# Tail of the attention kernel: last two value steps split by query half over the two pv banks, with the tail matmuls rebanked and reordered

A Trainium2 kernel in raw Bass, reviewed for correctness before it was run.

## The reference

~~~python
import numpy as np
import jax
import jax.numpy as jnp
def _softmax(x, axis=-1):
    return jax.nn.softmax(x, axis=axis)
def _gelu(x):
    return jax.nn.gelu(x, approximate=True)
def _silu(x):
    return jax.nn.silu(x)
def _sigmoid(x):
    return jax.nn.sigmoid(x)
def _layernorm(x, axis=-1, eps=1e-05):
    m = jnp.mean(x, axis=axis, keepdims=True)
    v = jnp.var(x, axis=axis, keepdims=True)
    return (x - m) / jnp.sqrt(v + eps)
def _scatter_add(tgt, idx, src, axis=0):
    return tgt.at[idx].add(src)
def _segment_sum(src, seg, n):
    return jax.ops.segment_sum(src, seg, n)
kernel_name = 'mk_seq_preln_d1_jaxref_r8_bb622b'
def setup_inputs(seed: int=0):
    np.random.seed(seed)
    _w = jnp.asarray
    def _L0_attn_setup():
        import jax, jax.numpy as jnp
        import numpy as np
        B, S, D, H = (4, 256, 128, 16)
        HD = D // H
        LN_EPS = 1e-05
        KERN_EPS = 1e-06
        def kernel_func(q, k):
            scores = jnp.einsum('bhqd,bhkd->bhqk', q, k) / jnp.sqrt(jnp.asarray(HD, q.dtype))
            w = jax.nn.relu(scores)
            return w / (jnp.sum(w, axis=-1, keepdims=True) + KERN_EPS)
        key = jax.random.key(seed)
        k1, k2, k3 = jax.random.split(key, 3)
        scale = 1.0 / np.sqrt(D)
        return {'x': jax.random.normal(k1, (B, S, D), dtype=jnp.float32), 'w_qkv': jax.random.normal(k2, (D, 3 * D), dtype=jnp.float32) * scale, 'w_out': jax.random.normal(k3, (D, D), dtype=jnp.float32) * scale, 'b_out': jnp.zeros((D,), dtype=jnp.float32), 'gamma': jnp.ones((D,), dtype=jnp.float32), 'beta': jnp.zeros((D,), dtype=jnp.float32)}
    _L0_attn_in = _L0_attn_setup()
    def _L0_ffn_setup():
        import jax, jax.numpy as jnp
        import numpy as np
        INPUT_SIZE = 128
        OUTPUT_SIZE = 128
        key = jax.random.key(seed)
        kx, kt, kp, ktn, kpn = jax.random.split(key, 5)
        x = jax.random.normal(kx, (8, 256, INPUT_SIZE), dtype=jnp.float32)
        theta = jax.random.normal(kt, (INPUT_SIZE, OUTPUT_SIZE), dtype=jnp.float32) * 0.02
        phi = jax.random.normal(kp, (INPUT_SIZE, OUTPUT_SIZE), dtype=jnp.float32) * 0.02
        theta_noise = jax.random.normal(ktn, (INPUT_SIZE, OUTPUT_SIZE), dtype=jnp.float32) * 0.01
        phi_noise = jax.random.normal(kpn, (INPUT_SIZE, OUTPUT_SIZE), dtype=jnp.float32) * 0.01
        return {'x': x, 'theta': theta, 'phi': phi, 'theta_noise': theta_noise, 'phi_noise': phi_noise}
    _L0_ffn_in = _L0_ffn_setup()
    _d = {'L0_attn_x': _L0_attn_in['x'], 'L0_attn_w_qkv': _L0_attn_in['w_qkv'], 'L0_attn_w_out': _L0_attn_in['w_out'], 'L0_attn_b_out': _L0_attn_in['b_out'], 'L0_attn_gamma': _L0_attn_in['gamma'], 'L0_attn_beta': _L0_attn_in['beta'], 'L0_ffn_theta': _L0_ffn_in['theta'], 'L0_ffn_phi': _L0_ffn_in['phi'], 'L0_ffn_theta_noise': _L0_ffn_in['theta_noise'], 'L0_ffn_phi_noise': _L0_ffn_in['phi_noise']}
    _x0 = _d['L0_attn_x']
    _d['L0_attn_x'] = jax.random.normal(jax.random.fold_in(jax.random.key(seed), 1), (1, 2048, 128), dtype=_x0.dtype)
    del _x0
    return _d
def reference(L0_attn_x, L0_attn_w_qkv, L0_attn_w_out, L0_attn_b_out, L0_attn_gamma, L0_attn_beta, L0_ffn_theta, L0_ffn_phi, L0_ffn_theta_noise, L0_ffn_phi_noise):
    def _L0_attn_ref(x, w_qkv, w_out, b_out, gamma, beta):
        import jax, jax.numpy as jnp
        import numpy as np
        B, S, D, H = (4, 256, 128, 16)
        HD = D // H
        LN_EPS = 1e-05
        KERN_EPS = 1e-06
        def kernel_func(q, k):
            scores = jnp.einsum('bhqd,bhkd->bhqk', q, k) / jnp.sqrt(jnp.asarray(HD, q.dtype))
            w = jax.nn.relu(scores)
            return w / (jnp.sum(w, axis=-1, keepdims=True) + KERN_EPS)
        Bx, Sx, _ = x.shape
        qkv = (x @ w_qkv).reshape(Bx, Sx, H, 3 * HD)
        q, k, v = jnp.split(qkv, 3, axis=-1)
        q = q.transpose(0, 2, 1, 3)
        k = k.transpose(0, 2, 1, 3)
        v = v.transpose(0, 2, 1, 3)
        attn = kernel_func(q, k)
        out = jnp.einsum('bhqk,bhkd->bhqd', attn, v)
        out = out.transpose(0, 2, 1, 3).reshape(Bx, Sx, D)
        out = out @ w_out + b_out
        y = x + out
        mu = jnp.mean(y, axis=-1, keepdims=True)
        var = jnp.var(y, axis=-1, keepdims=True)
        return (y - mu) * jax.lax.rsqrt(var + LN_EPS) * gamma + beta
    def _L0_ffn_ref(x, theta, phi, theta_noise, phi_noise):
        import jax, jax.numpy as jnp
        import numpy as np
        INPUT_SIZE = 128
        OUTPUT_SIZE = 128
        real = jnp.einsum('bti,io->bto', x, jnp.cos(theta + theta_noise))
        imag = jnp.einsum('bti,io->bto', x, jnp.sin(phi + phi_noise))
        return jnp.sqrt(real * real + imag * imag)
    x = L0_attn_x
    x = x + _L0_attn_ref(_layernorm(x, axis=-1), L0_attn_w_qkv, L0_attn_w_out, L0_attn_b_out, L0_attn_gamma, L0_attn_beta)
    x = x + _L0_ffn_ref(_layernorm(x, axis=-1), L0_ffn_theta, L0_ffn_phi, L0_ffn_theta_noise, L0_ffn_phi_noise)
    return x
_drawn_inputs = setup_inputs
def setup_inputs(seed=0):
    import zlib
    import numpy as np
    out = dict(_drawn_inputs(seed))
    spreads = {'L0_attn_b_out': (0.0, 0.1), 'L0_attn_gamma': (1.0, 0.2), 'L0_attn_beta': (0.0, 0.1)}
    factors = {'L0_ffn_theta': 8.0, 'L0_ffn_theta_noise': 8.0}
    for name, (base, spread) in spreads.items():
        noise = np.random.default_rng([zlib.crc32(name.encode()), seed]).standard_normal(out[name].shape)
        drawn = base * np.exp(spread * noise) if base else spread * noise
        out[name] = jnp.asarray(drawn.astype(out[name].dtype))
    for name, factor in factors.items():
        out[name] = (out[name] * factor).astype(out[name].dtype)
    return out
~~~

## The kernel before

This version passed the check below.

Parts that the change does not touch are left out, as marked.

~~~python
import math
from contextlib import ExitStack
import concourse.bass as bass
from concourse import mybir
F32 = mybir.dt.float32
F32R = mybir.dt.float32r
ALU = mybir.AluOpType
ACT = mybir.ActivationFunctionType
P = 128
S, D, H = 2048, 128, 16
HD = D // H
NT = S // P
TPC = 4
NC = NT // TPC
CW = TPC * P
G = 4
HPG = H // G
VW = 32
STEPS = G * NT
W_STEPS = 4
WARM_UP = 12
PSUM_PAIRS = 3
LAG = 2
FIRST_BOTH_LATE = ((1, 11, 13, 15), (3, 8, 10, 12, 14), (0, 3, 8, 12), (3, 8, 11, 13))
BOTH_LATE = ((3, 7, 11, 13, 15), (3, 5, 7, 9, 11, 15), (3, 7, 11, 15), (3, 7, 11, 15))
LN_EPS = 1e-5
DEN_EPS = 1e-6 * math.sqrt(HD)
TWO_PI = 2 * math.pi
ROUND = 1.5 * 2.0**23
TWO_PI_PARTS = (6.28125, 0.0019340515136718750, TWO_PI - 6.28125 - 0.0019340515136718750)
PI_BELOW = 3.1415925
NORM_SEQ = 2
POST_SEQ = 7
# ... lines 34 to 44 left out
def block_kernel(nc, x, w_qkv, w_out, b_out, gamma, beta, theta, phi, theta_noise, phi_noise, out):
# ... lines 46 to 48 left out
    with ctx:
        def sb(name, shape, dt=F32):
            return ctx.enter_context(nc.sbuf_tensor(name, shape, dt))
        def sem(name):
            return ctx.enter_context(nc.semaphore(name))
# ... lines 54 to 81 left out
        pv_dram = nc.dram_tensor("pv_dram", [G, HPG, VW, CW], F32).ap()
        inverse_dram = nc.dram_tensor("inverse_dram", [H, CW], F32).ap()
# ... lines 84 to 111 left out
        sc = [ctx.enter_context(nc.psum_tensor(f"sc{i}", [P, 2, CW], F32)) for i in range(PSUM_PAIRS)]
        pv = [ctx.enter_context(nc.psum_tensor(f"pv{i}", [P, CW], F32)) for i in range(2)]
# ... lines 114 to 118 left out
        x_second = sem("x_second")
        w_rep_ready = sem("w_rep_ready")
        rows_own = sem("rows_own")
        xn_tile = sem("xn_tile")
        rep_done = sem("rep_done")
        k_head_ready = sem("k_head_ready")
        q_head_ready = sem("q_head_ready")
        rep_ready = sem("rep_ready")
        wqkv_loaded = sem("wqkv_loaded")
        consts_loaded = sem("consts_loaded")
        angles_loaded = sem("angles_loaded")
        ident_zero = sem("ident_zero")
        ident_ready = sem("ident_ready")
        w3_ready = sem("w3_ready")
        v_pad = sem("v_pad")
        ln_own = sem("ln_own")
        var_ready = sem("var_ready")
        rstd_ready = sem("rstd_ready")
        centred = sem("centred")
        xn_ready = sem("xn_ready")
        xT_done = sem("xT_done")
        xT_ready = sem("xT_ready")
        k_done = sem("k_done")
        q_done = sem("q_done")
        v_done = sem("v_done")
        k_hi_ready = sem("k_hi_ready")
        k_lo_ready = sem("k_lo_ready")
        q_hi_ready = sem("q_hi_ready")
        q_lo_ready = sem("q_lo_ready")
        v_ready = sem("v_ready")
        k0_loaded = [None] + [sem(f"k0_loaded{c}") for c in range(1, NC)]
        k_loaded = [None] + [sem(f"k_loaded{g}") for g in range(1, G)]
        q_loaded = [sem(f"q_loaded{g}") for g in range(G)]
        x_centred = sem("x_centred")
        xb_ready = sem("xb_ready")
        trig_own = sem("trig_own")
        angles_ready = sem("angles_ready")
        averager_ready = sem("averager_ready")
        trig_done = sem("trig_done")
        means_done = sem("means_done")
        ffn_w_ready = sem("ffn_w_ready")
        scores = [sem("scores_act"), sem("scores_dve")]
        relu = [sem("relu_act"), sem("relu_dve")]
        pv_done = sem("pv_done")
        pv_out = sem("pv_out")
        pvT_done = sem("pvT_done")
        pv_saved = sem("pv_saved")
        raw_loaded = sem("raw_loaded")
        sums_loaded = sem("sums_loaded")
        inverse_own = sem("inverse_own")
        inverse_ready = sem("inverse_ready")
        inverse_saved = sem("inverse_saved")
        scale_loaded = sem("scale_loaded")
        oT_three = sem("oT_three")
        o_zero = sem("o_zero")
        norm_own = sem("norm_own")
        normed = sem("normed")
        oT_done = sem("oT_done")
        oT_ready = sem("oT_ready")
        proj_done = sem("proj_done")
        y_ready = sem("y_ready")
        post_own = [sem("post_own0"), sem("post_own1")]
        iv_ready = [sem("iv_ready0"), sem("iv_ready1")]
        rs_ready = sem("rs_ready")
        x1_ready = sem("x1_ready")
        mean_back = sem("mean_back")
        x1T_done = sem("x1T_done")
        x1T_ready = sem("x1T_ready")
        ffn_done = sem("ffn_done")
        sq_ready = sem("sq_ready")
        sum_ready = sem("sum_ready")
        mag_ready = sem("mag_ready")
        x2_ready = sem("x2_ready")
        stored = sem("stored")
        means_own = sem("means_own")
        means_ready = sem("means_ready")
        wout_centred = sem("wout_centred")
        bias_centred = sem("bias_centred")
        x_tail_centred = sem("x_tail_centred")
        tail_ready = sem("tail_ready")
        scaled_done = sem("scaled_done")
        eps_ready = sem("eps_ready")
        tail_var = sem("tail_var")
        tail_std = sem("tail_std")
        tail_own = [sem("tail_own0"), sem("tail_own1")]
        def k_turn(c):
            return (4, 1, 2, 3)[c]
        def chunk(c):
            return bass.ds(c * TPC, TPC)
        class Part:
            def __init__(self, j, half=None):
# ... lines 210 to 220 left out
            def sl(self):
                return slice(self.lo, self.lo + self.tiles)
            def cols(self):
                return slice(self.lo * P, (self.lo + self.tiles) * P)
            def all(self):
                return range(self.lo, self.lo + self.tiles)
            def rows(self):
                return bass.ds(self.j * TPC + self.lo, self.tiles)
            def pieces(self):
                if self.half is None:
                    return [(2 * self.j + i, range(2 * i, 2 * i + 2), pv[1]) for i in range(2)]
                return [(2 * (self.j + self.half) + i, range(self.lo + i, self.lo + i + 1), bank)
                        for i, bank in enumerate((self.o_bank, self.y_bank))]
        def pair_bank(c, s, late):
            return (2 * (STEPS * c + s) + late) % PSUM_PAIRS
        def act_takes_both(c, s):
# ... lines 237 to 239 left out
        with nc.Block() as block:
            @block.sync
            def _(sp):
# ... lines 243 to 256 left out
                def store(part):
                    sp.wait_ge(x2_ready, part.n + 1 if part.half is None else part.j + 2 * part.half + 2)
                    sp.dma_start(out_v[:, part.rows(), :], x2[:, part.sl(), :]).then_inc(stored, 16)
                def save_values(c, g):
                    m = G * c + g
                    sp.wait_ge(pv_out, m + 1)
                    if g == 0 and c > 0:
                        sp.wait_ge(raw_loaded, 16 * c)
                        sp.wait_ge(sums_loaded, 16 * c)
                    sp.dma_start(pv_dram[g].rearrange("i v q -> (i v) q"), pv_sb[:, :]).then_inc(pv_saved, 16)
                def scale_values(c, groups):
                    heads = HPG * groups
# ... lines 269 to 279 left out
                    sp.dma_start(o_scale[0:HD * heads, :], inverse_dram[0:heads].unsqueeze(1).to_broadcast(
                        [heads, HD, CW])).then_inc(scale_loaded, 16)
                def next_queries(c, g):
                    if c == 0:
                        sp.wait_ge(q_lo_ready, c + 2)
                    for s in scores:
                        sp.wait_ge(s, STEPS * c + NT * (g + 1))
                    replicate_q(c + 1, g)
                sp.dma_start(x_sb[:, 0:2, :], x_v[:, 0:2, :]).then_inc(x_loaded[0], 16)
# ... lines 289 to 321 left out
            def _(pool):
# ... lines 323 to 326 left out
                def pad_v(g):
                    heads = slice(HPG * g, HPG * (g + 1))
                    nc.gpsimd.memset(v_sb[:, :, heads, HD + 1:VW], 0.0).then_inc(v_pad, 1)
                    nc.gpsimd.memset(v_sb[:, :, heads, HD:HD + 1], 1.0).then_inc(v_pad, 1)
                pad_v(0)
                pool.wait_ge(wqkv_loaded, 16)
                for n in (1, 0):
                    src = wqkv_sb[:, :].rearrange("p (h c d) -> p c h d", h=H, c=3)[:, n, 0:HPG]
                    nc.gpsimd.tensor_copy(w_rep[:, n, :].rearrange("p (h d j) -> p h d j", h=HPG, j=4),
                                          src.unsqueeze(3).to_broadcast([P, HPG, HD, 4])).then_inc(w_rep_ready, 1)
                for n in range(3):
                    src = wqkv_sb[:, :].rearrange("p (h c d) -> p c h d", h=H, c=3)[:, n]
# ... lines 339 to 355 left out
                nc.gpsimd.memset(averager[:, :], 1 / D).then_inc(averager_ready, 1)
                nc.gpsimd.memset(o_sb[:, :, 0:(G - 1) * HPG * HD], 0.0).then_inc(o_zero, 1)
                pool.wait_ge(xn_ready, NC - 1)
                pool.wait_ge(xn_tile, TPC)
# ... lines 360 to 364 left out
                for c in range(NC):
                    if c < NC - 1:
                        nc.gpsimd.tensor_tensor(xn[:, chunk(c), :], xn[:, chunk(c), :], row(bout_b, TPC),
                                                ALU.add).then_inc(xb_ready, 1)
                    pool.wait_ge(x_centred, c + 1)
                    nc.gpsimd.tensor_tensor(x_sb[:, chunk(c), :], x_sb[:, chunk(c), :], row(beta_b, TPC),
                                            ALU.add).then_inc(xb_ready, 1)
                def scale_o(c, groups):
                    rows = slice(0, HPG * HD * groups)
# ... lines 374 to 377 left out
                    nc.gpsimd.tensor_tensor(oT[rows, :], o_raw[rows, :], o_scale[rows, :],
                                            ALU.mult).then_inc(oT_ready if groups == G else oT_three, 1)
                def mean_again(part):
                    pool.wait_ge(x1_ready, part.n + 1)
                    nc.gpsimd.tensor_tensor(x2[:, part.sl(), :], x1[:, part.sl(), :],
                                            mv[:, part.rows(), 0:1].to_broadcast([P, part.tiles, D]),
                                            ALU.add).then_inc(mean_back, 1)
                def finish(part):
                    mean_again(part)
                    for n, tiles, _ in part.pieces():
                        sl = slice(tiles.start, tiles.stop)
                        pool.wait_ge(sq_ready, n + 1)
                        nc.gpsimd.tensor_tensor(mag[:, sl, :], sq[:, sl, 0, :], sq[:, sl, 1, :],
                                                ALU.add).then_inc(sum_ready, 1)
                    pool.wait_ge(mag_ready, 2 * part.n + 2)
                    pool.wait_ge(mean_back, part.n + 1)
                    nc.gpsimd.tensor_tensor(x2[:, :, :], x2[:, :, :], mag[:, :, :], ALU.add).then_inc(x2_ready, 1)
                def centred_tail():
                    last = chunk(NC - 1)
# ... lines 397 to 405 left out
                    nc.gpsimd.tensor_tensor(x_tail[:, 0, :, :], xn[:, last, :], row(bias_tail, TPC),
                                            ALU.add).then_inc(x_tail_centred, 1)
                    pool.wait_ge(x_tail_centred, 1)
                    nc.gpsimd.tensor_tensor(x_tail[:, 1, :, :], x_tail[:, 0, :, :], row(gamma_b, TPC),
# ... lines 410 to 425 left out
            def _(act):
# ... lines 427 to 429 left out
                def take_xT(c):
                    act.wait_ge(xT_done, c + 2)
                    nc.scalar.copy(xT[:, c * CW:(c + 1) * CW], xT_bank[c]).then_inc(xT_ready, 1)
                def take_k(c):
                    act.wait_ge(k_done, k_turn(c))
                    nc.scalar.copy(k_hi[:, c * CW:(c + 1) * CW], k_bank[c]).then_inc(k_hi_ready, 1)
                def take_q(c):
                    act.wait_ge(q_done, c + 1)
                    nc.scalar.copy(q_hi[:, c * CW:(c + 1) * CW], q_bank[c]).then_inc(q_hi_ready, 1)
                def take_v(c):
                    act.wait_ge(v_done, c + 1)
# ... lines 441 to 447 left out
                for half in range(2):
                    act.wait_ge(xT_done, half + 1)
                    cols = slice(half * 2 * P, (half + 1) * 2 * P)
                    nc.scalar.copy(xT[:, cols], xT_bank[0][:, half, 0:2 * P]).then_inc(xT_ready, 1)
                root(1)
                take_head(k_head, sc[1][:, 0, :], 0, k_head_ready)
# ... lines 454 to 457 left out
                def relu_step(c, s):
                    early, late = sc[pair_bank(c, s, 0)], sc[pair_bank(c, s, 1)]
                    act.wait_ge(scores[0], STEPS * c + s + 1)
                    nc.scalar.activation(w_buf[:, s % W_STEPS, 0, :], early[:, 0, :], ACT.Relu).then_inc(relu[0], 1)
                    act.wait_ge(scores[1], STEPS * c + s + 1)
                    n = 2 if act_takes_both(c, s) else 1
                    nc.scalar.activation(w_buf[:, s % W_STEPS, 2:2 + n, :], late[:, 0:n, :],
                                         ACT.Relu).then_inc(relu[0], 1)
                def take_pv(m, bank):
                    act.wait_ge(pv_done, m + 1)
                    act.wait_ge(pv_saved, 16 * m)
                    nc.scalar.copy(pv_sb[:, :], bank[:, :]).then_inc(pv_out, 1)
                def trig():
                    act.wait_ge(angles_ready, 1)
# ... lines 472 to 479 left out
                def post_root(part):
                    act.wait_ge(iv_ready[0], part.n + 1)
                    nc.scalar.activation(rs_p[:, part.sl()], iv_p[:, 0, part.sl()], ACT.Sqrt).then_inc(rs_ready, 1)
                def take_x1T(part):
                    act.wait_ge(x1T_done, part.n + 1)
                    nc.scalar.copy(x1T[:, part.cols()], part.x1_bank[:, 0:part.tiles * P]).then_inc(x1T_ready, 1)
                def square(part, i):
                    n, tiles, bank = part.pieces()[i]
                    act.wait_ge(ffn_done, n + 1)
                    nc.scalar.activation(sq[:, tiles.start:tiles.stop, :, :].rearrange("p t c d -> p (t c d)"),
                                         bank[:, 0:len(tiles) * 2 * D], ACT.Square).then_inc(sq_ready, 1)
                def magnitude(part, i):
                    n, tiles, _ = part.pieces()[i]
# ... lines 493 to 520 left out
                halves = [Part(NC - 1, 0), Part(NC - 1, 1)]
                act.wait_ge(pv_done, G * NC)
                act.wait_ge(pv_saved, 16 * (G * NC - 1))
                for part in halves:
                    nc.scalar.copy(pv_sb[:, part.cols()], pv[1][:, part.cols()]).then_inc(pv_out, 1)
                def tail_root(part):
                    act.wait_ge(tail_var, part.half + 1)
# ... lines 528 to 538 left out
            def _(dve):
# ... lines 540 to 559 left out
                def normalise_x(c):
                    dve.wait_ge(rstd_ready, c + 1)
                    for t in range(c * TPC, (c + 1) * TPC):
                        nc.vector.tensor_scalar(xn[:, t, :], x_sb[:, t, :], mv[:, t, 0:1], rstd[:, t:t + 1],
                                                ALU.subtract, ALU.mult).then_inc(xn_tile, 1)
                def low_part(lo, hi, hi_ready, lo_ready, c, bank, turn):
                    cols = slice(c * CW, (c + 1) * CW)
                    dve.wait_ge(hi_ready, turn)
# ... lines 568 to 571 left out
                def take_q(c):
                    low_part(q_lo, q_hi, q_hi_ready, q_lo_ready, c, q_bank[c], c + 1)
                def low_rows_of(out, head, bank, n, ready):
                    dve.wait_ge(ready, 1)
                    nc.vector.scalar_tensor_tensor(out=out, in0=head[:, :].bitcast(F32), scalar=low_rows[:, n:n + 1],
                                                   in1=bank, op0=ALU.mult, op1=ALU.add).then_inc(rep_ready, 1)
                statistics(0)
                normalise_x(0)
# ... lines 580 to 583 left out
                def relu_step(c, s):
                    early, late = sc[pair_bank(c, s, 0)], sc[pair_bank(c, s, 1)]
                    both = act_takes_both(c, s)
                    dve.wait_ge(scores[0], STEPS * c + s + 1)
                    nc.vector.tensor_scalar(w_buf[:, s % W_STEPS, 1, :], early[:, 1, :],
                                            0.0, None, ALU.max).then_inc(relu[1], 2 if both else 1)
                    if not both:
                        dve.wait_ge(scores[1], STEPS * c + s + 1)
                        nc.vector.tensor_scalar(w_buf[:, s % W_STEPS, 3, :], late[:, 1, :],
                                                0.0, None, ALU.max).then_inc(relu[1], 1)
                def normalise(half, bank, tiles):
                    own = Own(dve, norm_own, NORM_SEQ * half)
                    n = tiles.stop - tiles.start
# ... lines 597 to 632 left out
                def residual(part):
                    dve.wait_ge(proj_done, part.n + 1)
                    nc.vector.tensor_tensor(
                        y[:, part.sl(), :],
                        part.y_bank[:, 0:part.tiles * P].rearrange("p (t d) -> p t d", t=part.tiles),
                        xn[:, part.rows(), :], ALU.add).then_inc(y_ready, 1)
                    dve.wait_ge(y_ready, part.n + 1)
                def post_stats(part, src):
# ... lines 641 to 666 left out
                def centre_ffn_w():
                    dve.wait_ge(means_done, 1)
                    both = ffn_w[:, :, :].rearrange("p c d -> p (c d)")
                    nc.vector.tensor_tensor(both, both, pv[0][:, 0:2 * D], ALU.subtract).then_inc(ffn_w_ready, 1)
                def start_chain(part):
                    part.chain = Own(dve, *part.own)
# ... lines 673 to 680 left out
                            ((3, 15), lambda: dve.wait_ge(x2_ready, part.n + 1))]
                def run_pass(c, hooks):
                    for g in range(G):
                        for k in range(NT):
                            relu_step(c, NT * g + k)
                            for at, hook in hooks:
                                if at == (g, k):
                                    hook()
                trig = Own(dve, trig_own)
                run_pass(0, [((0, 0), lambda: take_k(1)), ((0, 1), lambda: statistics(3)),
                             ((0, 3), lambda: take_k(2)), ((0, 5), lambda: take_k(3)),
                             ((0, 6), lambda: take_k(0)), ((0, 7), lambda: take_q(0)),
                             ((1, 8), lambda: take_q(1)), ((2, 8), lambda: take_q(2)),
                             ((3, 8), lambda: take_q(3)), ((3, 13), centre_ffn_w)]
                         + [((1 + n // 8, 9 + n % 8 if n < 7 else n - 7), part)
                            for n, part in enumerate(trig_angles(trig))])
                dve.wait_ge(xb_ready, 2 * NC - 1)
                dve.wait_ge(consts_loaded, 64)
                def tail_means():
                    own = Own(dve, means_own)
                    nc.vector.tensor_reduce(row_means[:, 0:1], wout_sb[:, :], mybir.AxisListType.X, ALU.add)
                    own(nc.vector.tensor_reduce(row_means[:, 1:2], bout_b[:, :], mybir.AxisListType.X, ALU.add))
                    nc.vector.tensor_scalar_mul(row_means[:, :], row_means[:, :], 1 / D).then_inc(means_ready, 1)
                for c in range(1, NC):
                    run_pass(c, after_pass(c - 1) + ([((2, 4), tail_means)] if c == 1 else [])
                             + ([((3, 7), lambda: invert_sums(NC - 1, G - 1))] if c == NC - 1 else []))
                halves = [start_chain(Part(NC - 1, 0)), start_chain(Part(NC - 1, 1))]
                own = [Own(dve, tail_own[0]), Own(dve, tail_own[1])]
                def tail_stats(part):
                    dve.wait_ge(proj_done, part.n + 1)
                    for n, t in enumerate(part.all()):
                        last = nc.vector.bn_stats(stats_p[:, t, :], part.y_bank[:, n * P:(n + 1) * P])
                    own[part.half](last)
                def tail_variance(part):
                    for t in part.all():
                        last = nc.vector.bn_aggr(mv_p[:, t, :], stats_p[:, t, :])
                    last.then_inc(tail_var, 1)
                def tail_inverse(part):
                    dve.wait_ge(tail_std, part.half + 1)
                    own[part.half].later(nc.vector.reciprocal(rs_p[:, part.sl()], std_p[:, part.sl()]))
                def tail_x1(part):
                    dve.wait_ge(scaled_done, part.half + 1)
                    own[part.half].wait()
                    for n, t in enumerate(part.all()):
                        last = nc.vector.scalar_tensor_tensor(
                            out=x1[:, t, :], in0=pv[part.half][:, n * P:(n + 1) * P], scalar=rs_p[:, t:t + 1],
                            in1=x_sb[:, bass.ds(part.j * TPC + t, 1), :].rearrange("p o d -> p (o d)"),
                            op0=ALU.mult, op1=ALU.add)
                    last.then_inc(x1_ready, 1)
                    dve.wait_ge(x1_ready, part.n + 1)
                def tail_sum(part, i):
                    n, (t,), _ = part.pieces()[i]
                    dve.wait_ge(sq_ready, n + 1)
                    nc.vector.tensor_tensor(mag[:, t, :], sq[:, t, 0, :], sq[:, t, 1, :],
                                            ALU.add).then_inc(sum_ready, 1)
                def tail_finish(part, i):
                    n, (t,), _ = part.pieces()[i]
                    if i == 0:
                        dve.wait_ge(mean_back, part.n + 1)
                    dve.wait_ge(mag_ready, n + 1)
                    nc.vector.tensor_tensor(x2[:, t, :], x2[:, t, :], mag[:, t, :], ALU.add).then_inc(x2_ready, 1)
                for part in halves:
                    normalise(part.half, part.pv_bank, part.sl())
                first, second = halves
                tail_stats(first)
                tail_variance(first)
                tail_stats(second)
                tail_inverse(first)
                tail_variance(second)
                tail_x1(first)
                tail_inverse(second)
                tail_x1(second)
                for stage in (lambda p: post_stats(p, x1), lambda p: post_inverse(p, 1)):
                    for part in halves:
                        stage(part)
                dve.wait_ge(x2_ready, NC - 1)
                for stage in (tail_sum, tail_finish):
                    for part in halves:
                        stage(part, 0)
                        stage(part, 1)
            @block.tensor
            def _(pe):
                def transpose_first():
                    for t in range(TPC):
                        pe.wait_ge(xn_tile, t + 1)
                        last = nc.tensor.transpose(xT_bank[0][:, t // 2, t % 2 * P:(t % 2 + 1) * P], xn[:, t, :], ident[:, :])
                        if t % 2:
                            last.then_inc(xT_done, 1)
                def project_rep(n, bank):
                    pe.wait_ge(w_rep_ready, 2 - n)
                    nc.tensor.matmul(bank, w_rep[:, n, :], xT[:, 0:CW], start=True,
                                     stop=True).then_inc(rep_done, 1)
                def transpose_x(c):
                    pe.wait_ge(xn_ready, c)
                    if c == 2:
                        pe.wait_ge(xT_ready, 3)
                    elif c == 3:
                        pe.wait_ge(k_hi_ready, k_turn(2))
                        pe.wait_ge(k_lo_ready, k_turn(2))
                    for t in range(TPC):
                        last = nc.tensor.transpose(xT_bank[c][:, t * P:(t + 1) * P], xn[:, c * TPC + t, :],
                                                   ident[:, :])
                    last.then_inc(xT_done, 1)
                def project_k(c):
                    pe.wait_ge(xT_ready, c + 2)
                    if c == 2:
                        pe.wait_ge(v_ready, 2)
# ... lines 788 to 792 left out
                def project_q(c):
                    if c > 0:
                        pe.wait_ge(pv_out, c)
                    else:
                        pe.wait_ge(k_hi_ready, NC)
# ... lines 798 to 800 left out
                def project_v(c):
# ... lines 802 to 812 left out
                    last.then_inc(v_done, 1)
                def warm_up(n, bank):
                    for _ in range(n):
                        nc.tensor.matmul(bank[:, 0:P], ident[:, :], ident[:, :], start=True, stop=True)
# ... lines 817 to 825 left out
                def score_step(c, s):
                    g, k = divmod(s, NT)
                    first = c == 0
                    if k == 0:
                        if first and g == 0:
                            pe.wait_ge(rep_ready, 2)
                        else:
                            pe.wait_ge(q_loaded[g], 64 * (c + 1) - (64 if g == 0 else 0))
                    if first and g == 0 and k % TPC == 0 and k > 0:
                        pe.wait_ge(k0_loaded[k // TPC], 64)
                    if first and g > 0 and k == 0:
                        pe.wait_ge(k_loaded[g], 64)
                    for half in range(2):
# ... lines 839 to 853 left out
                        last.then_inc(scores[half], 1)
                def value_step(c, s):
                    g, k = divmod(s, NT)
                    first = c == 0
                    bank = pv[g % 2]
                    for r in relu:
                        pe.wait_ge(r, 2 * (STEPS * c + s) + 2)
                    if k == 0:
                        if first:
                            pe.wait_ge(v_pad, 2 * (g + 1))
                        if not first or g >= 2:
                            pe.wait_ge(pv_out, G * c + g - 1)
                        if first and g == 1:
                            pe.wait_ge(v_ready, NC)
# ... lines 868 to 885 left out
                    if k == NT - 1:
                        last.then_inc(pv_done, 1)
                def transpose_tiles(bank, src, tiles, done):
                    for n, t in enumerate(tiles):
                        last = nc.tensor.transpose(bank[:, n * P:(n + 1) * P], src(t), ident[:, :])
                    last.then_inc(done, 1)
                def transpose_pv(half, bank, tiles):
                    pe.wait_ge(pv_out, G * NC + half)
                    transpose_tiles(bank, lambda t: pv_sb[:, t * P:(t + 1) * P], tiles, pvT_done)
                def transpose_o(part):
# ... lines 896 to 898 left out
                def project_out(part):
                    pe.wait_ge(oT_ready, part.n + 1)
                    if part.half is None:
                        pe.wait_ge(pv_out, G * (part.j + 1))
                    else:
                        pe.wait_ge(oT_three, 1)
# ... lines 905 to 908 left out
                def transpose_x1(part):
                    pe.wait_ge(x1_ready, part.n + 1)
                    if part.half is None:
                        pe.wait_ge(pv_out, G * part.j + G + 1)
                    transpose_tiles(part.x1_bank, lambda t: x1[:, t, :], part.all(), x1T_done)
                def ffn_means():
# ... lines 915 to 917 left out
                    pe.wait_ge(q_lo_ready, NC)
                    nc.tensor.matmul(pv[0][:, 0:2 * D], averager[:, :], ffn_w[:, :, :].rearrange("p c d -> p (c d)"),
                                     start=True, stop=True).then_inc(means_done, 1)
                def ffn(part, i):
                    n, tiles, bank = part.pieces()[i]
                    if i == 0:
                        pe.wait_ge(x1T_ready, part.n + 1)
                        if part.half is None:
                            pe.wait_ge(pv_out, G * part.j + G + 2)
                    elif part.half is None:
                        pe.wait_ge(sq_ready, n)
                    for m, t in enumerate(tiles):
                        last = nc.tensor.matmul(bank[:, m * 2 * D:(m + 1) * 2 * D], x1T[:, t * P:(t + 1) * P],
                                                ffn_w[:, :, :].rearrange("p c d -> p (c d)"), start=True, stop=True)
                    last.then_inc(ffn_done, 1)
                def after_pass(j):
                    part = Part(j)
                    return [((0, 12), lambda: project_out(part)),
                            ((1, 11), lambda: transpose_x1(part)), ((2, 4), lambda: ffn(part, 0)),
                            ((2, 8), lambda: ffn(part, 1))]
                def run_pass(c, hooks):
                    for s in range(STEPS):
                        score_step(c, s)
                        if s < LAG and c > 0:
                            value_step(c - 1, STEPS - LAG + s)
                        if s == 0:
                            if c == 0:
                                project_k(1)
                            continue
                        g, k = divmod(s - 1, NT)
                        for at, hook in hooks:
                            if at == (g, k):
                                hook()
                        if s >= LAG:
                            value_step(c, s - LAG)
                run_pass(0, [((0, 0), lambda: transpose_x(2)), ((0, 1), lambda: project_v(1)),
                             ((0, 2), lambda: project_k(2)), ((0, 3), lambda: transpose_x(3)),
                             ((0, 4), lambda: project_k(3)), ((0, 5), lambda: project_k(0)),
                             ((0, 6), lambda: project_q(0)), ((0, 7), lambda: project_v(2)),
                             ((0, 9), lambda: project_v(3))]
                         + [((c, 7), lambda c=c: project_q(c)) for c in range(1, NC)] + [((3, 11), ffn_means)])
                pe.wait_ge(consts_loaded, 64)
                pe.wait_ge(ffn_w_ready, 1)
                for c in range(1, NC):
                    run_pass(c, after_pass(c - 1))
                for s in range(STEPS - LAG, STEPS):
                    value_step(NC - 1, s)
                halves = [Part(NC - 1, 0), Part(NC - 1, 1)]
                first, second = halves
                def tail_x(part, which, bank):
                    nc.tensor.matmul(bank[:, 0:part.tiles * P], ident[:, :],
                                     x_tail[:, which, part.sl(), :].rearrange("p t d -> p (t d)"),
                                     start=True, stop=False)
                def project_tail(part, which, bank, done):
                    if which == 0:
                        pe.wait_ge(oT_ready, part.n + 1)
                        pe.wait_ge(oT_three, 1)
                    for n, t in enumerate(part.all()):
                        last = nc.tensor.matmul(bank[:, n * P:(n + 1) * P], oT[:, t * P:(t + 1) * P],
                                                wout_tail[:, which, :], start=False, stop=n == part.tiles - 1)
                    last.then_inc(done, 1)
                pe.wait_ge(tail_ready, 2)
                tail_x(first, 1, pv[0])
                for part in halves:
                    transpose_pv(part.half, part.pv_bank, part.all())
                tail_x(first, 0, first.y_bank)
                transpose_o(first)
                transpose_o(second)
                project_tail(first, 0, first.y_bank, proj_done)
                tail_x(second, 0, second.y_bank)
                project_tail(second, 0, second.y_bank, proj_done)
                project_tail(first, 1, pv[0], scaled_done)
                tail_x(second, 1, pv[1])
                project_tail(second, 1, pv[1], scaled_done)
                for part in halves:
                    transpose_x1(part)
                for part in halves:
                    ffn(part, 0)
                    ffn(part, 1)
_INS = ["x", "w_qkv", "w_out", "b_out", "gamma", "beta", "theta", "phi", "theta_noise", "phi_noise"]
def kernel(**inputs):
    import numpy as np
    import concourse.bacc as bacc
    from concourse.bass_utils import run_bass_kernel_spmd
    nc = bacc.Bacc("TRN2", target_bir_lowering=False, num_devices=1)
    arrays, args = {}, []
    for name in _INS:
        full = ("L0_attn_" if name in _INS[:6] else "L0_ffn_") + name
        a = np.ascontiguousarray(inputs[full])
        arrays[f"{name}_dram"] = a
        args.append(nc.dram_tensor(f"{name}_dram", a.shape, mybir.dt.from_np(a.dtype), kind="ExternalInput").ap())
    args.append(nc.dram_tensor("out_dram", (1, S, D), F32, kind="ExternalOutput").ap())
    block_kernel(nc, *args)
    r = run_bass_kernel_spmd(nc, [arrays], core_ids=[0])
    return r.results[0]["out_dram"]
~~~

## The change

The change shortens the serial tail after the last chunk's scores. The last `LAG` value steps run for query columns 0:256 first, so that ScalarE can evacuate `pv[1]` while TensorE computes columns 256:512 into the idle bank `pv[0]`. VectorE then adds that late contribution to the evacuated partial sum in `pv_sb`. The scaled-residual matmuls exchange banks to match, and the first of the first half's two feed-forward matmuls, `ffn(first, 0)`, moves ahead of the second half's transpose.

~~~diff
--- before.py
+++ after.py
@@ -160,8 +160,9 @@
         scores = [sem("scores_act"), sem("scores_dve")]
         relu = [sem("relu_act"), sem("relu_dve")]
         pv_done = sem("pv_done")
         pv_out = sem("pv_out")
+        pv_added = sem("pv_added")
         pvT_done = sem("pvT_done")
         pv_saved = sem("pv_saved")
         raw_loaded = sem("raw_loaded")
         sums_loaded = sem("sums_loaded")
@@ -722,9 +723,9 @@
                     dve.wait_ge(scaled_done, part.half + 1)
                     own[part.half].wait()
                     for n, t in enumerate(part.all()):
                         last = nc.vector.scalar_tensor_tensor(
-                            out=x1[:, t, :], in0=pv[part.half][:, n * P:(n + 1) * P], scalar=rs_p[:, t:t + 1],
+                            out=x1[:, t, :], in0=pv[1 - part.half][:, n * P:(n + 1) * P], scalar=rs_p[:, t:t + 1],
                             in1=x_sb[:, bass.ds(part.j * TPC + t, 1), :].rearrange("p o d -> p (o d)"),
                             op0=ALU.mult, op1=ALU.add)
                     last.then_inc(x1_ready, 1)
                     dve.wait_ge(x1_ready, part.n + 1)
@@ -738,8 +739,13 @@
                     if i == 0:
                         dve.wait_ge(mean_back, part.n + 1)
                     dve.wait_ge(mag_ready, n + 1)
                     nc.vector.tensor_tensor(x2[:, t, :], x2[:, t, :], mag[:, t, :], ALU.add).then_inc(x2_ready, 1)
+                dve.wait_ge(pv_out, G * NC + 1)
+                dve.wait_ge(pv_done, G * NC + 1)
+                late = slice(CW // 2, CW)
+                nc.vector.tensor_tensor(pv_sb[:, late], pv[0][:, 0:CW // 2], pv_sb[:, late],
+                                        ALU.add).then_inc(pv_added, 1)
                 for part in halves:
                     normalise(part.half, part.pv_bank, part.sl())
                 first, second = halves
                 tail_stats(first)
@@ -959,10 +965,24 @@
                 pe.wait_ge(consts_loaded, 64)
                 pe.wait_ge(ffn_w_ready, 1)
                 for c in range(1, NC):
                     run_pass(c, after_pass(c - 1))
+                def value_half(s, bank, half, first, last):
+                    g, k = divmod(s, NT)
+                    cols = slice(half * CW // 2, (half + 1) * CW // 2)
+                    out_cols = slice(0, CW // 2) if half else cols
+                    for r in relu:
+                        pe.wait_ge(r, 2 * (STEPS * (NC - 1) + s) + 2)
+                    for i in range(HPG):
+                        mm = nc.tensor.matmul(bank[32 * i:32 * i + 32, out_cols], v_sb[:, k, HPG * g + i, :],
+                                              w_buf[:, s % W_STEPS, i, cols], start=first, stop=last)
+                    if last:
+                        mm.then_inc(pv_done, 1)
                 for s in range(STEPS - LAG, STEPS):
-                    value_step(NC - 1, s)
+                    value_half(s, pv[1], 0, False, s == STEPS - 1)
+                pe.wait_ge(pv_out, G * NC - 1)
+                for s in range(STEPS - LAG, STEPS):
+                    value_half(s, pv[0], 1, s == STEPS - LAG, s == STEPS - 1)
                 halves = [Part(NC - 1, 0), Part(NC - 1, 1)]
                 first, second = halves
                 def tail_x(part, which, bank):
                     nc.tensor.matmul(bank[:, 0:part.tiles * P], ident[:, :],
@@ -976,25 +996,27 @@
                         last = nc.tensor.matmul(bank[:, n * P:(n + 1) * P], oT[:, t * P:(t + 1) * P],
                                                 wout_tail[:, which, :], start=False, stop=n == part.tiles - 1)
                     last.then_inc(done, 1)
                 pe.wait_ge(tail_ready, 2)
-                tail_x(first, 1, pv[0])
-                for part in halves:
-                    transpose_pv(part.half, part.pv_bank, part.all())
+                transpose_pv(0, first.pv_bank, first.all())
+                tail_x(first, 1, pv[1])
+                pe.wait_ge(pv_added, 1)
+                transpose_pv(1, second.pv_bank, second.all())
                 tail_x(first, 0, first.y_bank)
                 transpose_o(first)
                 transpose_o(second)
                 project_tail(first, 0, first.y_bank, proj_done)
                 tail_x(second, 0, second.y_bank)
                 project_tail(second, 0, second.y_bank, proj_done)
-                project_tail(first, 1, pv[0], scaled_done)
-                tail_x(second, 1, pv[1])
-                project_tail(second, 1, pv[1], scaled_done)
-                for part in halves:
-                    transpose_x1(part)
-                for part in halves:
-                    ffn(part, 0)
-                    ffn(part, 1)
+                project_tail(first, 1, pv[1], scaled_done)
+                tail_x(second, 1, pv[0])
+                project_tail(second, 1, pv[0], scaled_done)
+                transpose_x1(first)
+                ffn(first, 0)
+                transpose_x1(second)
+                ffn(first, 1)
+                ffn(second, 0)
+                ffn(second, 1)
 _INS = ["x", "w_qkv", "w_out", "b_out", "gamma", "beta", "theta", "phi", "theta_noise", "phi_noise"]
 def kernel(**inputs):
     import numpy as np
     import concourse.bacc as bacc
~~~

## The check

The check is the build for the chip, then a run in the instruction-level simulator with its race detector on. The run must end, and the outputs must be finite and agree with the reference within bounds. The ways it can end:

A. it passes
B. a data race: two accesses to the same memory (SBUF, PSUM or DRAM) that nothing orders, a PSUM bank conflict among them
C. a semaphore race: a wait that different increments can meet, or an increment or clear that is not ordered with a wait and can change what the wait sees
D. deadlock or hang: instructions wait on each other for ever, whether the build finds the cycle, the simulator stops, or the run times out
E. NaN or inf turns up in an output or on the way
F. wrong values: finite, but they differ from the reference by more than the check allows
G. a read of memory that was never written or still holds another tile's data, or an access out of bounds
H. the build refuses the kernel: no space, an operand or instruction that the hardware rules do not allow, or a check of the builder such as low-precision accumulation
I. the chip stops the program with an error

## The review, before the run

**Least trusted: `tail_x(first, 1, pv[1])`.** ScalarE empties `pv[1]` with two copies, columns 0:256 and then 256:512. Each increments `pv_out`, taking it from 15 to 16 and then 17. TensorE reaches this `tail_x` after `transpose_pv(0, ...)`, whose wait is `pv_out >= G * NC + 0 = 16`. That proves only the first copy is complete.

The matmul then writes `pv[1][:, 0:256]` on all partitions while the second copy may still read `pv[1][:, 256:512]`. The columns are disjoint, but a [128, 512] fp32 tensor is one 2 KiB bank, so both touch the same bank in all four quadrants. The Trainium skill's page "PSUM — Partial Sum Buffer" says two engines on one bank and quadrant collide even at disjoint columns.

TensorE's other waits before this point are `relu` at 512, `pv_out` at 15 and `tail_ready` at 2. None follows the second copy. The wait that would cover it, `pe.wait_ge(pv_added, 1)`, stands one line below.

The old code wrote `pv[0]` here. It wrote `pv[1]` only after `transpose_pv(1)` had waited for 17. The eight half-width value matmuls and two transposes probably give the copy time to finish, but that is timing, not ordering. A checker that works on bank ordering reports it; one that compares bytes or simulated overlap may not.

**Second doubt: the hidden `x1_bank` of a half.** `tail_x1` now reads `pv[1 - part.half]`, and `Part` is unchanged. If `x1_bank` is `pv[half]`, `transpose_x1(first)` overwrites `pv[0]` while VectorE reads the second half's scaled sum there. If it reuses `pv_bank`, this is safe. The lines shown do not settle it.

**Checked and found safe**
- `pv_done`: 15 earlier groups, then one increment per `value_half` pass, giving 16 and 17. ScalarE waits for 16 and VectorE for 17.
- Reuse of `pv[0]` by the late half: its last reader is `take_pv(14)`, which brings `pv_out` to 15. TensorE waits for `G * NC - 1 = 15`.
- Written bits: head i has its own 32-partition quadrant. In `pv[0]`, `start` is set at s = 62 only, and s = 63 accumulates. In `pv[1]`, `start=False` continues k = 0 to 13.
- The late columns of `pv[1]` never receive a `stop`. The old `project_tail` likewise stopped only its last tile and passed, so an unstopped column alone should not be refused.
- `w_buf` slots 2 and 3: no relu follows step 63, so both passes may read them. The relu waits are 510 and 512, and 512 is the total.
- Slices: `half * CW // 2` gives 0:256 and 256:512. The late output goes to 0:256, which VectorE reads back.
- VectorE add: it waits for `pv_out` 17 and `pv_done` 17. It has one PSUM input and one SBUF input and updates `pv_sb` in place element for element. `transpose_pv(1)` waits for `pv_added`; `transpose_pv(0)` reads only columns 0:256.
- `tail_x(second, 1, pv[0])` follows the `pv_added` wait, so VectorE's read of `pv[0]` is finished.
- `tail_x1(first)` reads `pv[1]` after `scaled_done` reaches 1, and by then TensorE has moved to `pv[0]`.
- Reordered feed-forward: `ffn(first, 0)` needs `x1T_ready`, which needs only the first transpose. `transpose_x1(second)` needs only VectorE. No cycle is visible, and the order of `ffn_done` and `x1T_done` increments is unchanged.
- `ffn(first, ...)` banks: `o_bank` was released through `oT_ready`. `y_bank` was released because `tail_stats(first)` precedes `x1_ready`.
- Numerics: only the fp32 summation order changes.

The hidden body of `value_step` might pass an operand form that `value_half` lacks, which leaves a small chance of a build refusal.

Chances: A 35, B 54, C 2, D 2, E 1, F 2, G 1, H 2, I 1.

Forecast: B.

## The result

The version failed with a data race.

~~~text
PsumBankConflict: PSUM bank conflict (core 0): PE WRITE(pv1) and the earlier Activation READ(pv1) both use PSUM bank 7, partitions 0-31, and nothing orders them: the earlier instruction is Activation instruction #579 and engine PE is only synchronized with Activation instructions through #578. Two engines may not access one 2048-byte PSUM bank within the same 32-partition quadrant at the same time, reads included and whether or not their bytes overlap (here partitions 0-127 on Activation and 0-127 on PE): the bank is one single-ported RAM per partition and the hardware does not arbitrate. On trn2 the NEFF runs to completion and NRT reports TRAINIUM_NC_ERROR_TYPE_PSUM_COLLISION (NRT_EXEC_COMPLETED_WITH_ERR, code 1004), a colliding read can return corrupted data and a colliding Activation or DVE write is mostly dropped; measured for every pairing of a PE write, an Activation read or write and a DVE read or write in one block, clean across quadrants and across banks. Order the two with a semaphore wait, or put them on different banks. (neuron-cc's scheduler fences such pairs, in a pass concourse does not run; Tile serializes the accesses to each PSUM bank.)
Prior Instruction I-1550 : ACT TensorCopy out=[dt.float32@pv_sb_set+256:[[512, 128], [1, 256]]] in=[dt.float32@pv1_set+256:[[512, 128], [1, 256]]]  update:S[pv_out]++1
Current Instruction I-6613 :  PE Matmult out=[dt.float32@pv1_set:[[512, 128], [1, 256]]] in=[dt.float32@x_tail_set+512:[[1024, 128], [1, 256]], dt.float32@ident_set:[[128, 128], [1, 128]]] start_tensor_calc=True stop_tensor_calc=False tile_size=(128, 128) tile_position=(0, 0) 
~~~

## The repair

A later version passed the same check. Against the failing version:

~~~diff
--- before.py
+++ after.py
@@ -992,18 +992,19 @@
                     if which == 0:
                         pe.wait_ge(oT_ready, part.n + 1)
                         pe.wait_ge(oT_three, 1)
                     for n, t in enumerate(part.all()):
                         last = nc.tensor.matmul(bank[:, n * P:(n + 1) * P], oT[:, t * P:(t + 1) * P],
                                                 wout_tail[:, which, :], start=False, stop=n == part.tiles - 1)
                     last.then_inc(done, 1)
                 pe.wait_ge(tail_ready, 2)
                 transpose_pv(0, first.pv_bank, first.all())
+                pe.wait_ge(pv_out, G * NC + 1)
                 tail_x(first, 1, pv[1])
                 pe.wait_ge(pv_added, 1)
                 transpose_pv(1, second.pv_bank, second.all())
                 tail_x(first, 0, first.y_bank)
                 transpose_o(first)
                 transpose_o(second)
                 project_tail(first, 0, first.y_bank, proj_done)
                 tail_x(second, 0, second.y_bank)
                 project_tail(second, 0, second.y_bank, proj_done)
~~~

## Why

**Fault.** The change moves the scaled-residual matmul of the first half from `pv[0]` to `pv[1]` and places it between the two transposes:

`transpose_pv(0, first.pv_bank, first.all())`
`tail_x(first, 1, pv[1])`
`pe.wait_ge(pv_added, 1)`

`pv[1]` is emptied by ScalarE in two parts, by `nc.scalar.copy(pv_sb[:, part.cols()], pv[1][:, part.cols()]).then_inc(pv_out, 1)` for each half.

**The counts.** `pv_out` stands at 15 after the earlier evacuations (m = 0 to 14), because G * NC is 16. The copy of columns 0:256 makes it 16, and the copy of columns 256:512 makes it 17.

The PE waits that stand before this `tail_x` and after the last `run_pass` are these:

- `pe.wait_ge(pv_out, G * NC - 1)` needs 15.
- `pe.wait_ge(tail_ready, 2)` proved nothing about the second copy. The checker found PE ordered only through the Activation instruction before it.
- `pe.wait_ge(pv_out, G * NC + half)` inside `transpose_pv(0, ...)` needs 16.
- The relu waits reach at most 512. ScalarE's relu increments come before its two copies.

So PE knows of the first copy only. This matches the message: PE is "only synchronized with Activation instructions through #578", and the conflicting one is "#579". The operands agree as well. The ACT instruction reads `pv1_set+256`, 256 columns wide, and writes `pv_sb_set+256`. The PE instruction writes `pv1_set` at column 0 and reads `x_tail_set+512`, which is `which` = 1 for the first half.

The columns do not meet, but `pv[1]` is one bank (512 fp32, 2 KiB) and both accesses cover partitions 0-127. The rule is kept per bank and quadrant, so this counts as a conflict.

The earlier version used `pv[0]` for this matmul. After the last value step it wrote `pv[1]` only behind the wait for 17 inside `transpose_pv` for the second half.

**Repair.** The only line added is `pe.wait_ge(pv_out, G * NC + 1)`, directly before `tail_x(first, 1, pv[1])`. It makes PE wait for 17, which the second copy posts on its completion.

This is a true ordering, so it cures the fault and does not merely quiet the check. It cannot hang: the copies depend on `pv_done` reaching 16 and on `pv_saved`, and PE posts that `pv_done` in its first `value_half` pass, well before. The later version passed. The 17 asked for inside `transpose_pv(1, ...)` is already met when PE gets there, as the wait on `pv_added` implied before the repair too.

The rest of the change stayed as it was and passed with the repair. That includes the split value steps, the VectorE add into `pv_sb`, the exchanged banks in `tail_x1` and the reordered feed-forward matmuls. None of them caused this failure.

Placing `tail_x` below `pe.wait_ge(pv_added, 1)` should also order the pair, since VectorE waits for `pv_out` 17 before that add. This is not run, and it would hold the matmul back behind the add as well.

**Not settled.** The message does not say whether the two accesses overlapped in time. It says only that nothing orders them.

## On a chip

It could do harm on a chip: the Trainium skill's "PSUM — Partial Sum Buffer" reports that a TensorE write and a ScalarE read of one bank and quadrant, even at disjoint columns, raise `PSUM_COLLISION` (status 1004) and that colliding reads mostly return wrong data, here columns 256:512 of the last head group's partial sums. Harm depends on whether the two overlap in time. No chip run shows whether they would.

## The review in hindsight

The review named the exact line and the right letter. The deciding step was counting `pv_out` as 15, 16, 17 and setting it against the wait inside `transpose_pv(0, ...)`: "That proves only the first copy is complete." It then treated the 2 KiB bank, not the columns, as the unit of conflict.

One step is not established: "The eight half-width value matmuls and two transposes probably give the copy time to finish". If PE is held at `pv_out >= 16`, the value matmuls are already behind it. Only the two transposes then run beside the second copy, which ScalarE issues right after the first. The margin may therefore be smaller than that sentence suggests. The review itself called this timing, not ordering, and the result does not show which case holds.

The second doubt, over `x1_bank`, did not come true: the repaired version leaves that part alone and passed.

## What to carry to other kernels

When an evacuation of a PSUM bank is split by columns into parts over the same quadrants so that other work can start sooner, the bank is free for another engine's write only after the last part. Count the semaphore to that last increment, and do not reason from disjoint columns, because the conflict is per 2 KiB bank and 32-partition quadrant. When a change exchanges two banks, redo for each moved instruction the question of which other engines last read or wrote its new bank and which earlier wait covers each of those accesses. A wait that stands one line below the access does not order it.
